# A change to a kernel

A Trainium2 kernel in Tile for eight cores. Each change is traced through the code before it is run; then its result is given, and at the end why.

## The inputs

From the reference program:

~~~python
kernel_name = 'mk_conv_seq_d2_conv_nchw1024_r2_ce673d'
~~~

The reference program's inputs, by name, type and shape, before any split over the cores:

~~~text
x: bfloat16 [32, 512, 14, 14]
L0_conv_w1: bfloat16 [128, 512, 1, 1]
L0_conv_b1: bfloat16 [128]
L0_conv_g1: bfloat16 [128]
L0_conv_be1: bfloat16 [128]
L0_conv_w2: bfloat16 [128, 128, 3, 3]
L0_conv_b2: bfloat16 [128]
L0_conv_g2: bfloat16 [128]
L0_conv_be2: bfloat16 [128]
L0_conv_w3: bfloat16 [512, 128, 1, 1]
L0_conv_b3: bfloat16 [512]
L0_conv_g3: bfloat16 [512]
L0_conv_be3: bfloat16 [512]
L0_conv_residual_scale: bfloat16 [1]
L1_conv_w1: bfloat16 [128, 512, 1, 1]
L1_conv_w2: bfloat16 [128, 128, 3, 3]
L1_conv_w3: bfloat16 [512, 128, 1, 1]
L1_conv_bias1b: bfloat16 [1]
L1_conv_bias2a: bfloat16 [1]
L1_conv_bias2b: bfloat16 [1]
L1_conv_bias3a: bfloat16 [1]
L1_conv_bias3b: bfloat16 [1]
L1_conv_rscale: bfloat16 [1]
L1_conv_rbias: bfloat16 [1]
~~~

## The kernel

This version passes the check below.

~~~python
from contextlib import ExitStack
import numpy as np
import concourse.bass as bass
import concourse.tile as tile
from concourse import mybir
from concourse.libnrt import (
    PhysicalAddress,
    get_dma_mask_from_physical,
    logical_to_physical_core_id,
)
BF = mybir.dt.bfloat16
F32 = mybir.dt.float32
ACTF = mybir.ActivationFunctionType
ALU = mybir.AluOpType
AX = mybir.AxisListType
ET = mybir.EngineType
N_CORES = 8
IMGS = 4
HW = 196
NJ = 4
NPIX = 32 * HW
EPS = 1e-5
def input_shard_spec():
    return {"x": (("core_a", "core_b", "hbm"), None, None, None)}
def kernel(tc, ins, outs):
    nc = tc.nc
    out = outs[0]
    x = ins["x"]
    GROUPS = [list(range(N_CORES))]
    const = np.zeros((97, 8), np.float32)
    for r in range(96):
        c = r % 12
        if c < 3 or c in (7, 10):
            const[r, 0] = (1.0 if c < 3 else 98.0) / NPIX
            const[r, 1] = -const[r, 0]
        else:
            const[r, 2] = 1.0 / NPIX
    const[96, 2] = 1.0
    const[:32, 3] = 1.0 / NPIX
    for r in range(64):
        const[r, 4 + (0, 1, 2, 0, 1, 3, 2, 3)[r % 8]] = 1.0 / NPIX
    const[64, 4:8] = 1.0
    const_dram = nc.inline_tensor(const)
    with ExitStack() as ctx:
        sb = ctx.enter_context(tc.sbuf_pool(name="sb", bufs=1))
        ps = ctx.enter_context(tc.psum_pool(name="ps", bufs=1))
        def bank(i, name, shape=(128, 512), dt=F32):
            return ps.tile(list(shape), dt, tag=f"b{i}", bufs=1, name=name)
        xs = [sb.tile([128, NJ, HW], BF, name=f"x{n}") for n in range(IMGS)]
        wl1 = sb.tile([128, 2176], BF, name="wl1")
        w1n = [sb.tile([128, 512], BF, name="w1n0")[:], wl1[:, 0:512]]
        w2n = [sb.tile([128, 1152], BF, name="w2n0")[:], wl1[:, 512:1664]]
        w3n = [sb.tile([128, 512], BF, name="w3n0")[:], wl1[:, 1664:2176]]
        cst = sb.tile([97, 8], F32, name="cst")
        identf = sb.tile([128, 128], F32, name="identf")
        identb = sb.tile([128, 128], BF, name="identb")
        gb = sb.tile([128, 12], BF, name="gb")
        gf = sb.tile([128, 12], F32, name="gf")
        obl = sb.tile([128, 3], BF, name="obl")
        bw = sb.tile([2, 3, 128], BF, name="bw")
        bsc = sb.tile([2, 3], BF, name="bsc")
        one2 = sb.tile([2, HW], BF, name="one2")
        rb2 = sb.tile([2, HW], BF, name="rb2")
        rsc = sb.tile([128, 1], BF, name="rsc")
        junk = sb.tile([128, 512], BF, name="junk")
        pace = sb.tile([128, 128], BF, name="pace")
        junkv = sb.tile([128, 512], BF, name="junkv")
        recv = [sb.tile([97, 128], F32, name=f"recv{k}") for k in range(2)]
        recvm = sb.tile([32, 128], F32, name="recvm")
        recvq = sb.tile([65, 128], F32, name="recvq")
        slots = sb.tile([128, 28, NJ, HW], BF, name="slots")
        def col(name):
            return ins[name].rearrange("(p o) -> p o", o=1)
        def load_x(eng, n, j0=0, j1=NJ):
            eng.dma_start(
                out=xs[n][:, j0:j1, :],
                in_=x[n].rearrange("(p j) h w -> p j (h w)", p=128)[:, j0:j1, :],
            )
        def load_w(eng, l, which):
            if which == 3:
                eng.dma_start(
                    out=w3n[l],
                    in_=ins[f"L{l}_conv_w3"].rearrange("(p j) i h w -> p (j i h w)", j=NJ),
                )
            else:
                t = (w1n if which == 1 else w2n)[l]
                eng.dma_start(
                    out=t, in_=ins[f"L{l}_conv_w{which}"].rearrange("o i h w -> o (i h w)")
                )
        for t in recv:
            nc.vector.memset(t[:], EPS)
        nc.vector.memset(recvq[:], EPS)
        nc.gpsimd.memset(identb[:], 1.0)
        nc.gpsimd.memset(identf[:], 1.0)
        nc.gpsimd.affine_select(
            out=identf[:], in_=identf[:], compare_op=ALU.is_equal, fill=0.0, base=0,
            pattern=[[-1, 128]], channel_multiplier=1,
        )
        nc.gpsimd.affine_select(
            out=identb[:], in_=identb[:], compare_op=ALU.is_equal, fill=0.0, base=0,
            pattern=[[-1, 128]], channel_multiplier=1,
        )
        load_w(nc.sync, 0, 1)
        load_x(nc.scalar, 0, 0, 2)
        load_x(nc.scalar, 0, 2, 4)
        nc.sync.dma_start(out=rsc[:], in_=col("L0_conv_residual_scale").to_broadcast([128, 1]))
        load_x(nc.sync, 1)
        load_x(nc.scalar, 2)
        load_x(nc.sync, 3, 0, 2)
        load_x(nc.sync, 3, 2, 4)
        nc.gpsimd.dma_start(out=cst[:], in_=const_dram[:, :])
        load_w(nc.sync, 0, 2)
        load_w(nc.sync, 0, 3)
        for c, nm in enumerate(["L0_conv_g1", "L0_conv_be1", "L0_conv_g2", "L0_conv_be2"]):
            nc.sync.dma_start(out=gb[:, c : c + 1], in_=col(nm))
        for c, nm in enumerate(["L0_conv_g3", "L0_conv_be3"]):
            nc.sync.dma_start(
                out=gb[:, 4 + 4 * c : 8 + 4 * c], in_=ins[nm].rearrange("(p j) -> p j", j=NJ)
            )
        BIAS = [["bias1b", "bias2b", "bias3b"], ["bias2a", "bias3a", "rbias"]]
        for i in range(2):
            for k in range(3):
                nc.sync.dma_start(
                    out=bsc[i : i + 1, k : k + 1], in_=col(f"L1_conv_{BIAS[i][k]}")
                )
        for k, nm in enumerate(("rscale", "bias3b", "rbias")):
            nc.sync.dma_start(
                out=obl[:, k : k + 1], in_=col(f"L1_conv_{nm}").to_broadcast([128, 1])
            )
        a1 = [sb.tile([128, 14, 14], BF, name=f"a1_{n}") for n in range(IMGS)]
        c1s = [sb.tile([128, 14, 14], BF, name=f"c1s{n}") for n in range(IMGS)]
        w1t = [sb.tile([128, NJ, 128], BF, name=f"w1t{l}") for l in range(2)]
        w2t = [sb.tile([128, 9, 128], BF, name=f"w2t{l}") for l in range(2)]
        w3t = [sb.tile([128, NJ, 128], BF, name=f"w3t{l}") for l in range(2)]
        obf = sb.tile([128, 3], F32, name="obf")
        rsf = obf[:, 0:1]
        sp = sb.tile([128, 2], F32, name="sp")
        g3 = sb.tile([128, 8], F32, name="g3")
        tiny = sb.tile([128, 2], F32, name="tiny")
        w1v = [w1n[l].rearrange("o (p j) -> o j p", j=NJ) for l in range(2)]
        w2v = [w2n[l].rearrange("o (i t) -> o t i", t=9) for l in range(2)]
        w3v = [w3n[l].rearrange("p (j i) -> p j i", j=NJ) for l in range(2)]
        with tc.collective(
            replica_groups=GROUPS,
            shared_outs=[
                recv[0][0:96, :], recv[1][0:96, :], recvm[:], recvq[0:64, :], slots[:],
            ],
            sems=4 + 7,
        ) as cc, tc.manual_schedule(engines={ET.PE, ET.Activation, ET.DVE, ET.Pool}):
            nc.vector.memset(junk[:], 0.0)
            zer = sb.tile([128, HW], BF, name="zer")
            nc.gpsimd.memset(zer[:], 0.0)
            nc.vector.memset(tiny[:], 1.0)
            nc.scalar.preload_act_table_set("natural_log_exp_and_others")
            def warm(p, k):
                for _ in range(k):
                    nc.tensor.matmul(
                        p[:, :], lhsT=junk[:, :128], rhs=junk[:], start=True, stop=True
                    )
            def transp(b, views, dst, engs):
                pt = bank(b, f"tr{nc.next_id()}", (128, 8, 128), BF)
                for i, v in enumerate(views):
                    nc.tensor.transpose(pt[:, i, :], v, identb[:])
                nb = len(views)
                if engs == "v":
                    nc.vector.tensor_copy(dst, pt[:, :nb, :])
                else:
                    nc.scalar.copy(dst, pt[:, :nb, :])
            def exchange(k, rows_ps, rsb, dst, eng="v"):
                if eng == "v":
                    nc.vector.tensor_copy(rsb[:], rows_ps)
                else:
                    nc.scalar.copy(rsb[:], rows_ps)
                inc = cc.remote_dma_broadcast_einops(
                    dst, rsb[:], remote_sem=cc.sems[k], repeat="R p c -> S (R p) c"
                )
                return inc
            def exchange_cols(k, st, tt, nr, dst):
                nc.vector.transpose(tt[:], st[:])
                inc = 0
                for b in range(4):
                    q = slice(32 * b, 32 * b + 32)
                    inc += cc.remote_dma_broadcast_einops(
                        dst[:, q], tt[32 * b : 32 * b + nr, :], remote_sem=cc.sems[k],
                        repeat="R c f -> S (R c) f",
                    )
                    trig[k].append(cc.last_trigger)
                return inc
            trig = {0: [], 1: [], 3: []}
            def arrived(k, *insts):
                for t in trig[k]:
                    for i in insts:
                        tc.declare_no_dep(
                            i.ins, t.ins, reason="own slot counted by the arrival semaphore"
                        )
            def bn_params(k, inc, gcol, bcol, red, wb):
                wt = cc.wait_inc(cc.sems[k], inc, acquire=[recv[k][0:96, :]])
                mm = nc.tensor.matmul(
                    red[:, 0:3], lhsT=recv[k][:], rhs=cst[:, 0:3], start=True, stop=True
                )
                arrived(k, wt, mm)
                warm(wb, 4)
                pr = sb.tile([128, 8], F32, name=f"pr{k}")
                nv, nmg, r, s, b = (pr[:, i : i + 1] for i in range(5))
                nc.vector.tensor_scalar(
                    out=nv, in0=red[:, 0:1], scalar1=red[:, 0:1], scalar2=red[:, 2:3],
                    op0=ALU.mult, op1=ALU.subtract,
                )
                nc.scalar.activation(r, nv, ACTF.Abs_reciprocal_sqrt)
                nc.vector.tensor_tensor(out=nmg, in0=red[:, 1:2], in1=gcol, op=ALU.mult)
                nc.vector.tensor_tensor(out=s, in0=r, in1=gcol, op=ALU.mult)
                nc.vector.scalar_tensor_tensor(
                    out=b, in0=r, scalar=nmg, in1=bcol, op0=ALU.mult, op1=ALU.add
                )
                return s, b
            TAPS = [4, 0, 1, 2, 3, 5, 6, 7, 8]
            def conv3x3(p, wt, src, first=True):
                pv = p[:, :HW].rearrange("p (h w) -> p h w", h=14)
                for i, t in enumerate(TAPS):
                    dy, dx = t // 3 - 1, t % 3 - 1
                    ya, yb, xa, xe = max(0, -dy), 14 - max(0, dy), max(0, -dx), 14 - max(0, dx)
                    nc.tensor.matmul(
                        pv[:, ya:yb, xa:xe], lhsT=wt[:, t, :],
                        rhs=src[:, ya + dy : yb + dy, xa + dx : xe + dx],
                        start=first and i == 0, stop=i == 8,
                    )
            def stats(p, st, n):
                if n == 3:
                    v = st[:, 6:12].rearrange("p (h s) -> p h s", s=3)
                    nc.vector.bn_stats(out=v, in_=p[:, :HW])
                    nc.vector.scalar_tensor_tensor(
                        out=v[:, :, 0], in0=v[:, :, 1], scalar=98.0, in1=v[:, :, 1],
                        op0=ALU.mult, op1=ALU.mult,
                    )
                    return
                nc.vector.reduce_sum(out=st[:, n : n + 1], in_=p[:, :HW], axis=AX.X)
                nc.scalar.activation(
                    junkv[:, :HW], p[:, :HW], ACTF.Square, accum_out=st[:, 3 + n : 4 + n]
                )
            y1 = [bank(n, f"y1_{n}") for n in range(IMGS)]
            warm(y1[3], 4)
            for b, j0, j1 in ((6, 0, 1), (5, 1, 2), (4, 2, 4)):
                transp(b, [w1v[0][:, j, :] for j in range(j0, j1)], w1t[0][:, j0:j1, :], "v")
            nc.scalar.activation(sp[:, 0:1], rsc[:], ACTF.Abs)
            nc.scalar.activation(sp[:, 0:1], sp[:, 0:1], ACTF.Exp, scale=-1.0)
            nc.scalar.activation(sp[:, 0:1], sp[:, 0:1], ACTF.Ln, bias=1.0)
            st1 = sb.tile([128, 32], F32, name="st1")
            st2 = sb.tile([128, 32], F32, name="st2")
            qc = sb.tile([128, 32], F32, name="qc")
            tt = [sb.tile([128, 32], F32, name=f"tt{k}") for k in range(3)]
            for t in (st1, st2, qc):
                nc.gpsimd.memset(t[:], 0.0)
            nc.gpsimd.tensor_scalar(
                out=sp[:, 1:2], in0=rsc[:], scalar1=0.0, scalar2=sp[:, 0:1],
                op0=ALU.max, op1=ALU.add,
            )
            for n in (0, 1, 2, 3):
                for j in range(NJ):
                    nc.tensor.matmul(
                        y1[n][:, :HW], lhsT=w1t[0][:, j, :], rhs=xs[n][:, j, :],
                        start=j == 0, stop=j == NJ - 1,
                    )
                stats(y1[n], st1, n)
            inc = exchange_cols(0, st1, tt[0], 12, recv[0][0:96, :])
            nc.scalar.preload_act_table_set("abs_reciprocal_sqrt_and_small")
            tr = bank(6, "trw2a", (128, 8, 128), BF)
            tr2 = bank(5, "trw2b", (128, 8, 128), BF)
            for t in range(5):
                nc.tensor.transpose(tr[:, t, :], w2v[0][:, t, :], identb[:])
            for t in range(5, 9):
                nc.tensor.transpose(tr2[:, t - 5, :], w2v[0][:, t, :], identb[:])
            nc.vector.tensor_copy(w2t[0][:, 0:5, :], tr[:, 0:5, :])
            nc.vector.tensor_copy(w2t[0][:, 5:9, :], tr2[:, 0:4, :])
            tr3 = bank(4, "trw3", (128, 8, 128), BF)
            for j in range(NJ):
                nc.tensor.transpose(tr3[:, j, :], w3v[0][:, j, :], identb[:])
            nc.gpsimd.tensor_copy(gf[:], gb[:])
            nc.gpsimd.tensor_scalar(
                out=g3[:], in0=gf[:, 4:12], scalar1=sp[:, 1:2], scalar2=None, op0=ALU.mult
            )
            xb = [sb.tile([128, 2, HW], F32, name=f"xb{n}") for n in range(IMGS)]
            def fold(n):
                for j in range(2):
                    nc.gpsimd.tensor_scalar(
                        out=xb[n][:, j, :], in0=xs[n][:, j, :], scalar1=g3[:, 4 + j : 5 + j],
                        scalar2=None, op0=ALU.add,
                    )
            fold(0)
            fold(1)
            nc.scalar.copy(w3t[0][:], tr3[:, 0:4, :])
            red1 = bank(7, "red1")
            warm(red1, 1)
            wb = bank(5, "warm1b")
            s1, b1 = bn_params(0, inc, gf[:, 0:1], gf[:, 1:2], red1, wb)
            def norm_relu(eng, dst, src, s, b, tmp, accum=None):
                if eng == "a":
                    nc.scalar.activation(dst, src, ACTF.Relu, bias=b, scale=s, accum_out=accum)
                else:
                    nc.vector.tensor_scalar(
                        out=tmp, in0=src, scalar1=s, scalar2=b, op0=ALU.mult, op1=ALU.add
                    )
            def img(ap):
                return ap.rearrange("p (h w) -> p h w", h=14)
            for n in range(IMGS):
                src = y1[n][:, :HW]
                if n % 2 == 0:
                    nc.scalar.activation(
                        a1[n][:], img(src), ACTF.Relu, bias=b1, scale=s1
                    )
                else:
                    tmp = sb.tile([128, HW], F32, name=f"t1_{n}")
                    nc.vector.tensor_scalar(
                        out=tmp[:], in0=src, scalar1=s1, scalar2=b1, op0=ALU.mult, op1=ALU.add
                    )
                    nc.vector.tensor_scalar(
                        out=a1[n][:], in0=img(tmp[:]), scalar1=0.0, scalar2=None,
                        op0=ALU.max,
                    )
            nc.vector.tensor_copy(wl1[0:1, 0:1665:832], s1[0:1, :].to_broadcast([1, 3]))
            for w in (1, 2, 3):
                load_w(nc.sync, 1, w)
            y2 = [bank(b, f"y2_{n}") for n, b in enumerate((4, 5, 0, 1))]
            for n in range(IMGS):
                conv3x3(y2[n], w2t[0], a1[n])
                stats(y2[n], st2, n)
                if n == 1:
                    nc.gpsimd.memset(one2[:], 1.0)
                    nc.gpsimd.memset(rb2[:], 1.0)
                    for k in range(3):
                        nc.gpsimd.tensor_copy(bw[:, k, :], bsc[:, k : k + 1].to_broadcast([2, 128]))
                    nc.gpsimd.tensor_copy(obf[:], obl[:])
                    nc.gpsimd.tensor_scalar(
                        out=rb2[0:1, :], in0=rb2[0:1, :], scalar1=obf[0:1, 0:1], scalar2=None,
                        op0=ALU.mult,
                    )
                    nc.gpsimd.tensor_scalar(
                        out=obf[:, 1:2], in0=obf[:, 1:2], scalar1=rsf, scalar2=obf[:, 2:3],
                        op0=ALU.mult, op1=ALU.add,
                    )
            inc = exchange_cols(1, st2, tt[1], 12, recv[1][0:96, :])
            tr = bank(6, "trw1", (128, 8, 128), BF)
            for j in range(NJ):
                nc.tensor.transpose(tr[:, j, :], w1v[1][:, j, :], identb[:])
            fold(2)
            fold(3)
            nc.vector.tensor_copy(w1t[1][:], tr[:, 0:4, :])
            tr = bank(2, "trw2c", (128, 8, 128), BF)
            tr2 = bank(3, "trw2d", (128, 8, 128), BF)
            for t in range(5):
                nc.tensor.transpose(tr[:, t, :], w2v[1][:, t, :], identb[:])
            for t in range(5, 9):
                nc.tensor.transpose(tr2[:, t - 5, :], w2v[1][:, t, :], identb[:])
            nc.scalar.copy(w2t[1][:, 0:5, :], tr[:, 0:5, :])
            nc.vector.tensor_copy(w2t[1][:, 5:9, :], tr2[:, 0:4, :])
            wb = bank(6, "warm2")
            warm(wb, 1)
            red2 = bank(7, "red2")
            wb = bank(3, "warm2b")
            s2, b2 = bn_params(1, inc, gf[:, 2:3], gf[:, 3:4], red2, wb)
            a2 = sb.tile([128, IMGS, HW], BF, name="a2")
            asum = sb.tile([128, IMGS], F32, name="asum")
            def act2(n, eng):
                src = y2[n][:, :HW]
                if eng == "a":
                    nc.scalar.activation(
                        a2[:, n, :], src, ACTF.Relu, bias=b2, scale=s2,
                        accum_out=asum[:, n : n + 1],
                    )
                else:
                    tmp = sb.tile([128, HW], F32, name=f"t2_{n}")
                    nc.vector.tensor_scalar(
                        out=tmp[:], in0=src, scalar1=s2, scalar2=b2, op0=ALU.mult, op1=ALU.add
                    )
                    nc.vector.scalar_tensor_tensor(
                        out=a2[:, n, :], in0=tmp[:], scalar=0.0, in1=zer[:], op0=ALU.max,
                        op1=ALU.add, accum_out=asum[:, n : n + 1],
                    )
            act2(2, "a")
            act2(3, "v")
            act2(0, "a")
            act2(1, "a")
            bn = sb.tile([128, 5, 2, 3], F32, name="bn")
            rsm = sb.tile([4, 128], F32, name="rsm")
            dve_tiles = {(0, 1): 0, (1, 1): 1, (2, 1): 2, (0, 0): 3, (1, 0): 4}
            act_cols = {(3, 1): 5, (2, 0): 6, (3, 0): 7}
            rowm = bank(7, "rowm")
            for c, order, banks in ((1, (0, 1, 2, 3), (2, 3, 6, 0)), (0, (0, 2, 1, 3), (1, 4, 5, 2))):
                for j, b in zip(order, banks):
                    p = bank(b, f"y3_{c}_{j}")
                    nc.tensor.matmul(
                        p[:, : 2 * HW], lhsT=w3t[0][:, j, :], rhs=a2[:, 2 * c : 2 * c + 2, :],
                        start=True, stop=True,
                    )
                    if (j, c) in dve_tiles:
                        nc.vector.bn_stats(out=bn[:, dve_tiles[j, c], :, :], in_=p[:, : 2 * HW])
                    else:
                        k = act_cols[j, c]
                        nc.scalar.activation(
                            junkv[:, : 2 * HW], p[:, : 2 * HW], ACTF.Square,
                            accum_out=qc[:, k : k + 1],
                        )
                if c == 1:
                    nc.tensor.matmul(
                        rowm[0:4, :128], lhsT=asum[:], rhs=identf[:], start=True, stop=True
                    )
                    incm = exchange(2, rowm[0:4, :128], rsm, recvm[:], "a")
            nc.vector.scalar_tensor_tensor(
                out=bn[:, :, :, 0], in0=bn[:, :, :, 1], scalar=float(HW), in1=bn[:, :, :, 1],
                op0=ALU.mult, op1=ALU.mult,
            )
            nc.vector.tensor_reduce(
                out=qc[:, 0:5], in_=bn[:, :, :, 0::2], axis=AX.XY, op=ALU.add
            )
            incq = exchange_cols(3, qc, tt[2], 8, recvq[0:64, :])
            tr = bank(6, "trw3b", (128, 8, 128), BF)
            for j in range(NJ):
                nc.tensor.transpose(tr[:, j, :], w3v[1][:, j, :], identb[:])
            nc.scalar.activation(w3t[1][:], tr[:, 0:4, :], ACTF.Copy, scale=rsf)
            wb = bank(3, "warm3a")
            warm(wb, 3)
            cc.wait_inc(cc.sems[2], incm, acquire=[recvm[:]])
            ma = bank(2, "ma")
            nc.tensor.matmul(ma[:, 0:1], lhsT=recvm[:], rhs=cst[0:32, 3:4], start=True, stop=True)
            mf = sb.tile([128, 2], F32, name="mf")
            mh = sb.tile([128, 3], BF, name="mh")
            nc.vector.tensor_copy(mh[:, 0:1], ma[:, 0:1])
            nc.vector.tensor_copy(mf[:, 0:1], ma[:, 0:1])
            nc.vector.tensor_tensor(out=mh[:, 1:2], in0=mf[:, 0:1], in1=mh[:, 0:1], op=ALU.subtract)
            nc.vector.tensor_tensor(out=mf[:, 1:2], in0=mf[:, 0:1], in1=mh[:, 0:1], op=ALU.subtract)
            nc.vector.tensor_tensor(out=mh[:, 2:3], in0=mf[:, 1:2], in1=mh[:, 1:2], op=ALU.subtract)
            a2c = sb.tile([128, IMGS, HW], BF, name="a2c")
            nc.vector.tensor_scalar(
                out=a2c[:, 0, :], in0=a2[:, 0, :], scalar1=mf[:, 0:1], scalar2=None, op0=ALU.subtract
            )
            SET = [(0, 3, 6, 7), (1, 4, 5, 2)]
            y3c = {}
            def Y(n):
                for h in range(2):
                    p = bank(SET[n % 2][h], f"y3c_{n}_{h}")
                    y3c[n, h] = p
                    for jj in range(2):
                        nc.tensor.matmul(
                            p[:, jj * HW : (jj + 1) * HW], lhsT=w3t[0][:, 2 * h + jj, :],
                            rhs=a2c[:, n, :], start=True, stop=True,
                        )
            warm(wb, 2)
            m3p = bank(2, "m3p")
            for j in range(NJ):
                nc.tensor.matmul(
                    m3p[:, 3 * j : 3 * j + 3], lhsT=w3t[0][:, j, :], rhs=mh[:], start=True, stop=True
                )
            nm3 = sb.tile([128, NJ], F32, name="nm3")
            msq = sb.tile([128, NJ], F32, name="msq")
            nc.vector.tensor_reduce(
                out=nm3[:], in_=m3p[:, 0:12].rearrange("p (j k) -> p j k", k=3), axis=AX.X, op=ALU.add
            )
            nc.vector.tensor_tensor(out=msq[:], in0=nm3[:], in1=nm3[:], op=ALU.mult)
            wt = cc.wait_inc(cc.sems[3], incq, acquire=[recvq[0:64, :]])
            red3 = bank(7, "red3")
            mm = nc.tensor.matmul(
                red3[:, 0:4], lhsT=recvq[:], rhs=cst[0:65, 4:8], start=True, stop=True
            )
            arrived(3, wt, mm)
            Y(0)
            wb = bank(4, "warm3")
            warm(wb, 1)
            v3 = sb.tile([128, NJ], F32, name="v3")
            r3 = sb.tile([128, NJ], F32, name="r3")
            s3 = sb.tile([128, NJ], F32, name="s3")
            nc.vector.tensor_tensor(out=v3[:], in0=red3[:, 0:4], in1=msq[:], op=ALU.subtract)
            nc.scalar.activation(r3[:], v3[:], ACTF.Abs_reciprocal_sqrt)
            nc.vector.tensor_scalar(
                out=a2c[:, 1:4, :], in0=a2[:, 1:4, :], scalar1=mf[:, 0:1], scalar2=None,
                op0=ALU.subtract,
            )
            nc.vector.tensor_tensor(out=s3[:], in0=r3[:], in1=g3[:, 0:4], op=ALU.mult)
            x1 = [sb.tile([128, NJ, HW], BF, name=f"x1_{n}") for n in range(IMGS)]
            c2 = [sb.tile([128, HW], BF, name=f"c2_{n}") for n in range(IMGS)]
            os_ = [sb.tile([128, NJ, HW], BF, name=f"o{n}") for n in range(IMGS)]
            c1b, c2b, c3b = {}, {}, {}
            tmps = {}
            def XA(n):
                t01 = sb.tile([128, 2, HW], F32, tag="t01", bufs=2, name=f"t01_{n}")
                t23 = sb.tile([128, 2, HW], BF, tag="t23", bufs=2, name=f"t23_{n}")
                u23 = sb.tile([128, 2, HW], BF, tag="u23", bufs=2, name=f"u23_{n}")
                for jj in range(2):
                    v = slice(jj * HW, (jj + 1) * HW)
                    nc.vector.scalar_tensor_tensor(
                        out=t01[:, jj, :], in0=y3c[n, 0][:, v], scalar=s3[:, jj : jj + 1],
                        in1=xb[n][:, jj, :], op0=ALU.mult, op1=ALU.add,
                    )
                    nc.scalar.activation(
                        t23[:, jj, :], y3c[n, 1][:, v], ACTF.Identity,
                        bias=g3[:, 6 + jj : 7 + jj], scale=s3[:, 2 + jj : 3 + jj],
                    )
                tmps[n] = t01, t23, u23
            def XR(n):
                nc.scalar.activation(x1[n][:, 0:2, :], tmps[n][0][:], ACTF.Relu)
            def XB(n):
                t01, t23, u23 = tmps[n]
                nc.vector.tensor_tensor(out=u23[:], in0=t23[:], in1=xs[n][:, 2:4, :], op=ALU.add)
                nc.vector.tensor_scalar(
                    out=x1[n][:, 2:4, :], in0=u23[:], scalar1=0.0, scalar2=None, op0=ALU.max
                )
            def C3bank(n, j):
                if n == 0:
                    if (n, j) not in c3b:
                        c3b[n, j] = bank((6, 7, 5, 2)[j], f"c3_{n}_{j}")
                    return c3b[n, j][:, :HW]
                h = j // 2
                if (n, h) not in c3b:
                    c3b[n, h] = bank(SET[n % 2][2 + h], f"c3_{n}_{h}")
                return c3b[n, h][:, (j % 2) * HW : (j % 2 + 1) * HW]
            def B3():
                for j in range(NJ):
                    nc.tensor.matmul(
                        C3bank(0, j), lhsT=bw[:, 2, :], rhs=rb2[:], start=True, stop=False
                    )
            def C1(n, j0=0, j1=NJ):
                if j0 == 0:
                    c1b[n] = bank(SET[n % 2][0], f"c1_{n}")
                p = c1b[n]
                if j0 == 0:
                    nc.tensor.matmul(
                        p[:, :HW], lhsT=bw[:, 0, :], rhs=one2[:], start=True, stop=False
                    )
                for j in range(j0, j1):
                    nc.tensor.matmul(
                        p[:, :HW], lhsT=w1t[1][:, j, :], rhs=x1[n][:, j, :],
                        start=False, stop=j == NJ - 1,
                    )
            def EV1(n):
                nc.scalar.copy(c1s[n][:], img(c1b[n][:, :HW]))
            def ID(n):
                if n == 0:
                    for j in range(NJ):
                        nc.tensor.matmul(
                            C3bank(0, j), lhsT=identb[:], rhs=x1[0][:, j, :], start=False, stop=False
                        )
                    return
                for h in range(2):
                    C3bank(n, 2 * h)
                    nc.tensor.matmul(
                        c3b[n, h][:, : 2 * HW], lhsT=identb[:], rhs=x1[n][:, 2 * h : 2 * h + 2, :],
                        start=True, stop=False,
                    )
            def C2(n):
                p = bank(SET[n % 2][1], f"c2b_{n}")
                c2b[n] = p
                nc.tensor.matmul(p[:, :HW], lhsT=bw[:, 1, :], rhs=one2[:], start=True, stop=False)
                conv3x3(p, w2t[1], c1s[n], False)
            def EV2(n):
                nc.scalar.copy(c2[n][:], c2b[n][:, :HW])
            def C3(n):
                for j in range(NJ):
                    nc.tensor.matmul(
                        C3bank(n, j), lhsT=w3t[1][:, j, :], rhs=c2[n][:],
                        start=False, stop=n == 0 or j % 2 == 1,
                    )
            def OUT(n):
                if n == 0:
                    for j in range(NJ):
                        if j % 2 == 0:
                            nc.vector.tensor_scalar(
                                out=os_[0][:, j, :], in0=C3bank(0, j), scalar1=0.0, scalar2=None,
                                op0=ALU.max,
                            )
                        else:
                            nc.scalar.activation(os_[0][:, j, :], C3bank(0, j), ACTF.Relu)
                    return
                nc.vector.tensor_scalar(
                    out=os_[n][:, 0:2, :],
                    in0=c3b[n, 0][:, : 2 * HW].rearrange("p (j f) -> p j f", j=2),
                    scalar1=obf[:, 1:2], scalar2=0.0, op0=ALU.add, op1=ALU.max,
                )
                nc.scalar.activation(
                    os_[n][:, 2:4, :], c3b[n, 1][:, : 2 * HW].rearrange("p (j f) -> p j f", j=2),
                    ACTF.Relu, bias=obf[:, 1:2],
                )
            XA(0)
            XR(0)
            XB(0)
            B3()
            Y(1)
            XA(1)
            XB(1)
            C1(0)
            EV1(0)
            XR(1)
            ID(0)
            C2(0)
            EV2(0)
            C1(1, 0, 2)
            C3(0)
            OUT(0)
            C1(1, 2, 4)
            EV1(1)
            Y(2)
            XA(2)
            XB(2)
            C2(1)
            EV2(1)
            XR(2)
            ID(1)
            C3(1)
            OUT(1)
            C1(2)
            EV1(2)
            Y(3)
            XA(3)
            XB(3)
            C2(2)
            EV2(2)
            XR(3)
            ID(2)
            C3(2)
            OUT(2)
            C1(3)
            EV1(3)
            C2(3)
            EV2(3)
            ID(3)
            C3(3)
            OUT(3)
            def rank_pa(arm, r):
                base = arm.logical - arm.logical % N_CORES
                phys = logical_to_physical_core_id(base + r, arm.node_id_4, trn_type="TRN2")
                return phys, PhysicalAddress.from_phys(phys, node_id=arm.node_id_4)
            ORD = (1, 3, 5, 7, 4, 2, 6)
            def pieces(n, k):
                return ((0, 2), (2, 4)) if n == 0 and k < 2 else ((0, 4),)
            for arm in tc.SwitchCoreId([ET.Pool]):
                me = arm.logical % N_CORES
                p0, pa0 = rank_pa(arm, 0)
                if me == 0:
                    for n in range(IMGS):
                        for k, r in enumerate(ORD):
                            one = get_dma_mask_from_physical(rank_pa(arm, r)[0], p0).bit_count()
                            cc.wait_inc(
                                cc.sems[4 + k], len(pieces(n, k)) * one,
                                acquire=[slots[:, 7 * n + k, :, :]],
                            )
                else:
                    mask = get_dma_mask_from_physical(arm.pa.phys, p0)
                    k = ORD.index(me)
                    for n in range(IMGS):
                        if k >= 2:
                            w = 64 if k < 4 else 128
                            nc.gpsimd.tensor_copy(pace[:, 0:w], os_[n][:, 3, 0:w])
                        for j0, j1 in pieces(n, k):
                            cc.remote_dma(
                                slots[:, 7 * n + k, j0:j1, :].rearrange("p j f -> p (j f)"),
                                os_[n][:, j0:j1, :].rearrange("p j f -> p (j f)"),
                                remote_sem=cc.sems[4 + k],
                                pid=pa0.pnc,
                                routing_id=pa0.rid,
                                dma_engine_mask=mask,
                            )
            pid = nc.sync.partition_id()
            with tc.If(pid == 0):
                def store(img, src):
                    nc.sync.dma_start(
                        out=out[img].rearrange("(p j) h w -> p j (h w)", p=128), in_=src
                    )
                store(0, os_[0][:])
                for n in range(IMGS):
                    for k, r in enumerate(ORD):
                        store(4 * r + n, slots[:, 7 * n + k, :, :])
                        if k == 4 and n + 1 < IMGS:
                            store(n + 1, os_[n + 1][:])
~~~

## The check

Each version is built for the chip and then run in the instruction-level simulator with its race detector on. The run must end, and the outputs must be finite and agree with the reference within bounds. A version can fail by a data race, a semaphore race, a deadlock, NaN or inf, wrong values, a read of memory that it has not written, or a refusal by the build. The simulator fills memory that was never written with NaN and refuses most reads of bytes that still belong to an earlier tile. Tile gives a tile its slot at its first write; tiles of one tag take their slots in the order in which the code first writes them, while other ready work may be reordered; a deadlock over slots is found when the kernel is built.

## Change 1, to the kernel above

~~~diff
--- before.py
+++ after.py
@@ -627,20 +627,15 @@
                 phys = logical_to_physical_core_id(base + r, arm.node_id_4, trn_type="TRN2")
                 return phys, PhysicalAddress.from_phys(phys, node_id=arm.node_id_4)
             ORD = (1, 3, 5, 7, 4, 2, 6)
+            REACH = [16 if r < 4 else 8 for r in ORD]
             def pieces(n, k):
                 return ((0, 2), (2, 4)) if n == 0 and k < 2 else ((0, 4),)
             for arm in tc.SwitchCoreId([ET.Pool]):
                 me = arm.logical % N_CORES
                 p0, pa0 = rank_pa(arm, 0)
-                if me == 0:
-                    for n in range(IMGS):
-                        for k, r in enumerate(ORD):
-                            one = get_dma_mask_from_physical(rank_pa(arm, r)[0], p0).bit_count()
-                            cc.wait_inc(
-                                cc.sems[4 + k], len(pieces(n, k)) * one,
-                                acquire=[slots[:, 7 * n + k, :, :]],
-                            )
-                else:
+                for k, r in enumerate(ORD):
+                    assert get_dma_mask_from_physical(rank_pa(arm, r)[0], p0).bit_count() == REACH[k]
+                if me != 0:
                     mask = get_dma_mask_from_physical(arm.pa.phys, p0)
                     k = ORD.index(me)
                     for n in range(IMGS):
@@ -656,7 +651,7 @@
                                 routing_id=pa0.rid,
                                 dma_engine_mask=mask,
                             )
-            pid = nc.sync.partition_id()
+            pid = nc.partition_id([ET.SP, ET.Pool])
             with tc.If(pid == 0):
                 def store(img, src):
                     nc.sync.dma_start(
@@ -665,6 +660,10 @@
                 store(0, os_[0][:])
                 for n in range(IMGS):
                     for k, r in enumerate(ORD):
+                        cc.wait_inc(
+                            cc.sems[4 + k], len(pieces(n, k)) * REACH[k],
+                            acquire=[slots[:, 7 * n + k, :, :]],
+                        )
                         store(4 * r + n, slots[:, 7 * n + k, :, :])
                         if k == 4 and n + 1 < IMGS:
                             store(n + 1, os_[n + 1][:])
~~~

### Trace

1. The hunks in order.
   - `REACH = [16 if r < 4 else 8 for r in ORD]` is new. With `ORD = (1, 3, 5, 7, 4, 2, 6)` it is [16, 16, 8, 8, 8, 16, 8].
   - The `me == 0` block is removed from the switch on Pool: 28 waits on `cc.sems[4..10]`, each acquiring `slots[:, 7n+k]`.
   - An assertion now runs in every arm, comparing each mask's bit count with `REACH[k]`. The sender branch becomes `if me != 0`.
   - `pid` comes from `nc.partition_id([ET.SP, ET.Pool])` instead of from SP alone.
   - The 28 waits reappear inside `tc.If(pid == 0)`, each before its store.

2. Waits removed against waits added. The old loops ran n = 0..3 and k = 0..6, and the new loops run the same ranges in the same order. At n=0, k=0 the old amount was `len(pieces(0, 0)) * one` = 2 × one, and the new one is 2 × 16 = 32. At n=0, k=2 (r=5) there is one piece, so the new amount is 8. At n=2, k=5 (r=2) it is 16. At n=3, k=6 (r=6) it is 8. If `one == REACH[k]`, every semaphore receives identical totals: `sems[4]` 32+16+16+16 = 80, `sems[6]` 4 × 8 = 32. No wait is lost or doubled.

3. Can `REACH` disagree with the real masks? Each sender uses `mask = get_dma_mask_from_physical(arm.pa.phys, p0)`, and the assertion evaluates the same function on `rank_pa(arm, r)[0]` and `p0`. A mismatch would therefore stop the build and could not become a hang. The body of that function is not printed. The Trainium skill's overview page gives two dies with four NeuronCores each, which fits a split at r < 4 if logical ranks stay grouped by die. It does not give the bit counts 16 and 8. The assertion covers every arm's base, so a placement with a different count would be caught. The printed lines contradict neither number, and this stays an open risk of refusal.

4. Which engine executes the moved wait? Formerly `cc.wait_inc` sat under `tc.SwitchCoreId([ET.Pool])`, where only Pool branches. That places this wait on Pool. The new condition lists SP and Pool, so the Pool wait and the SP DMA both have a branch value on their own engine. With the old SP-only `pid`, a Pool wait in the block would have lacked a condition. The changed `pid` supplies it.

5. Could another core execute a wait that nobody fulfils? On core 3, `pid == 0` is false on both engines, and both skip the body. Its Pool has already finished its arm: k = 1, with n = 0 as two pieces and n = 1..3 as one each. Core 0 takes no send path because `if me != 0` is false in its arm, so `ORD.index(0)` is never evaluated.

6. Does a cycle appear on core 0? Pool goes wait(0,0), wait(0,1), ..., wait(3,6). SP goes `store(0, os_[0])`, then each slot's store after its acquire. After k = 4 it stores `os_[n + 1]`, which depends on local DVE and ACT only. Pool waits for remote DMAs, and the senders issue them from `os_[n]` without needing anything from core 0's stores. The last exchange that core 0 must provide is `exchange_cols(3, ...)`, triggered before these loops. No sender depends on the new block, so the waits end.

7. Who writes `slots` before the first SP read? Remote rank `ORD[k]` writes `slots[:, 7n+k, j0:j1, :]`. For n=0, k=0 the pieces 0:2 and 2:4 cover all four j. For n=3, k=6 the index is 27, the last of 28. The new wait acquires exactly the slice that the following `store` names, so Tile has a write-like access on Pool and a read on SP with a dependency. The stores at (0,0), (1,3) (index 10) and (3,6) each have their own preceding acquire.

8. Can a partial count release a slot early? One sender reuses `sems[4+k]` for all n. The Trainium skill's DMA page warns that two DMAs in flight on one semaphore can meet an earlier threshold with mixed engine completions. At k=0 the threshold 32 follows two pieces, and the n=1 DMA could contribute on a fast engine. Formerly every k=0 slot's store came after the final threshold of 80, so the data was complete before any read. Now the n=0 store can start at 32. This is a genuine new exposure on silicon.

9. Does the check separate this from the earlier form? The per-n thresholds and per-slot acquires already existed, with the same semaphores and amounts. A detector that objects to different increments meeting a threshold would meet the same increments and the same acquire there. What is new is an actual SP read between thresholds. `os_[n]` is produced image by image. For k≥2, `pace` reads `os_[n]` before each send, but it orders no arrival. In a simulator that lands a sender's transfers in issue order, count 32 means both n=0 pieces are present. The printed code gives no stronger ordering, so a data race remains the main danger.

10. Outputs and operands. Row `4*r+n` for r = 1..7 gives 4..31, and `os_` gives 0..3, because k = 4 is reached for n = 0, 1, 2. All 32 images are written once. The DMAs move SBUF to DRAM on SP and touch no PSUM. No tile or space is added.

11. Weighing. Totals, branch engines, slice coverage and progress all close. Two risks remain: the constants behind the assertion, and the shared semaphore, which now gates a read per image. The riskiest new access is SP's read of `slots[:, 0]` at count 32. The line that closes it is the matching `cc.wait_inc(... acquire=[slots[:, 7 * n + k, :, :]])` directly before the store. The forecast is a pass, with a data race as the first alternative.

Verdict before the run: it passes the check (chance of passing: 72 in 100).

### Result

The version failed with a semaphore race.

~~~text
concourse.bass_interp.WorkerRaceCondition: Worker process crashed during simulation: 1 (exit code 1)
Worker 1 raised bass_rust.SemaphoreRace: SP (I-10478) waits for semaphore $105 collective_4_88 >= 32, which can be met by core 1 (I-734) (incremented it to 16), core 1 (I-735) (incremented it to 32) and also by core 1 (I-736) (incremented it to 48), core 1 (I-737) (incremented it to 64): on hardware the wait may pass after either.
~~~

## Trying a fix

Step 8 found this: `sems[4]` is $105, I-734 and I-735 are the counted n=0 pieces, I-736 (n=1) and I-737 (likely n=2) the unordered rest. All seven senders share the slip, so each `(n, k)` needs its own semaphore; spacing the sends would need replies.

~~~diff
--- before.py
+++ after.py
@@ -146,5 +146,5 @@
                 recv[0][0:96, :], recv[1][0:96, :], recvm[:], recvq[0:64, :], slots[:],
             ],
-            sems=4 + 7,
+            sems=4 + 7 * IMGS,
         ) as cc, tc.manual_schedule(engines={ET.PE, ET.Activation, ET.DVE, ET.Pool}):
             nc.vector.memset(junk[:], 0.0)
@@ -647,5 +647,5 @@
                                 slots[:, 7 * n + k, j0:j1, :].rearrange("p j f -> p (j f)"),
                                 os_[n][:, j0:j1, :].rearrange("p j f -> p (j f)"),
-                                remote_sem=cc.sems[4 + k],
+                                remote_sem=cc.sems[4 + 7 * n + k],
                                 pid=pa0.pnc,
                                 routing_id=pa0.rid,
@@ -662,5 +662,5 @@
                     for k, r in enumerate(ORD):
                         cc.wait_inc(
-                            cc.sems[4 + k], len(pieces(n, k)) * REACH[k],
+                            cc.sems[4 + 7 * n + k], len(pieces(n, k)) * REACH[k],
                             acquire=[slots[:, 7 * n + k, :, :]],
                         )
~~~

Each of the 28 semaphores now receives only the increments its one wait counts: 32 for the two split slots, 16 or 8 for the others, so no later image can meet a threshold. The highest index is 4 + 27 = 31, inside 32. The new risk is the semaphore total, 21 more than before; a second risk is the join of the block, where cores 1 to 7 skip the announced counts. A pass is likelier. Chance of passing: 80 in 100.

The patched version passed the check.

The run confirms that 28 arrival semaphores, each with one awaited total, build and pass; it was not run on a chip. The patch cures the fault: every wait of the change stays beside its store, and no overlap is given up, only 21 more semaphores. The cause calls I-736 and I-737 the "unordered rest", but the n=3 send, up to 80, belongs to it too. The cause's "each `(n, k)` needs its own semaphore" is too strict: one semaphore per image, awaited as 112, 80, 80 and 80, would also leave no increment uncounted, though each slot's store would then wait for all seven senders of its image. That form was not run here.

## Why change 1 failed

For a wait for at least a count, an increment that it did not count is safe when it is ordered after the wait, or after the increments that the wait counted. It races only when it is ordered after neither. Core 1's n=1 send is ordered after neither: core 0 sends nothing back after its wait, and issuing the sends in order on Pool does not order the increments of transfers that may be spread over several DMA engines. Before the change the stores of `slots` came after the join, so each waited for the largest total announced on its semaphore. For k=0 that was 80, all five sends, and none was left uncounted.

A chip is exposed too. The Trainium skill's DMA page measured that transfers in flight on one semaphore let a threshold pass before the earlier one has fully landed, and this store can then read a stale part of `slots`.

The trace in hindsight. Step 8 had the fault, but step 9 talked it away. It claimed that "the same increments and the same acquire" already stood in the passing code, although step 8 had just said that the stores there waited for 80; the intermediate counts there had no reader and were not waited on in between. It also assumed issue-order landing in the simulator, while the detector judges ordering. The printed loop shows no signal from core 0 back to core 1 between images. The first alternative was also named as a data race, not a semaphore race.

Step 4 placed the wait on Pool and step 6 had Pool run through the waits. By default `wait_inc` only declares the count and holds no engine; the later reader of the acquired slot waits, and the message names SP as the waiter. So step 4's placing of the wait on Pool, and step 6's Pool running through the waits, do not hold. Step 11 took the matching `cc.wait_inc` before the store as the line that closes the risk, but that wait is the one the detector rejects.

The risk of refusal in step 3 did not come true: the failing version already got past the assertion and into the simulator. The sums in step 2 and the slot indices in step 7 are right; equal totals were the wrong thing to settle the matter.

To carry over. When a change moves `wait_inc` counts between the readers of several remote transfers that share a semaphore, check whether every increment that an intermediate wait does not count is ordered behind that wait, or behind the increments that it counts. Equal final totals do not show that.
